# A change to a kernel

A Trainium2 kernel in raw Bass. Each change is traced through the code before it is run; then its result is given, and at the end why.

## The inputs

From the reference program:

~~~python
kernel_name = 'mk_gnn_ffn_d1_gnn_r8_e10ea5'
~~~

The reference program's inputs, by name, type and shape:

~~~text
x: float32 [3750, 256]
src: int32 [120000]
dst: int32 [120000]
edge_type_8: int32 [120000]
L0_gnn_conv_weights: float32 [8, 4, 256, 64]
L0_gnn_attn_l: float32 [8, 4, 64]
L0_gnn_attn_r: float32 [8, 4, 64]
L0_gnn_h_bias: float32 [256]
L0_ffn_Wr: float32 [256, 8]
L0_ffn_br: float32 [8]
L0_ffn_ln_g: float32 [8, 256]
L0_ffn_ln_b: float32 [8, 256]
L0_ffn_W1: float32 [8, 256, 1024]
L0_ffn_b1: float32 [8, 1024]
L0_ffn_W2: float32 [8, 1024, 256]
L0_ffn_b2: float32 [8, 256]
~~~

## The kernel

This version passes the check below. Parts that the changes do not touch are left out, as marked.

~~~python
from contextlib import ExitStack
import numpy as np
import concourse.bass as bass
import concourse.mybir as mybir
F32 = mybir.dt.float32
I32 = mybir.dt.int32
U32 = mybir.dt.uint32
ALU = mybir.AluOpType
ACT = mybir.ActivationFunctionType
AX = mybir.AxisListType
P = 128
N_NODES = 3750
N_EDGES = 120000
D = 256
HEADS = 4
HD = D // HEADS
RELS = 8
EXPERTS = 8
# ... lines 19 to 24 left out
UNIT = 128
BLK = 2
EBLOCKS = -(-N_EDGES // (BLK * UNIT))
# ... lines 28 to 30 left out
GU = GB * BLK
# ... lines 32 to 37 left out
BIG = 1.0e38
# ... lines 39 to 53 left out
def constants():
# ... lines 55 to 60 left out
    c[:, C_IOTA8:C_IOTA8 + RELS] = np.arange(RELS)[None, :]
# ... lines 62 to 88 left out
def mean_var(dve, step, stats, mean, var):
# ... lines 90 to 92 left out
    step(dve.scalar_tensor_tensor(mean, mean, 0.25, mean, ALU.mult, ALU.mult))
    step(dve.scalar_tensor_tensor(var, var, 1.0 / D, mean, ALU.mult, ALU.add))
    step(dve.tensor_tensor(mean, even, odd, ALU.add))
    step(dve.tensor_scalar(mean, mean, 0.5, None, ALU.mult))
def node_stage(nc, sb, x, conv, conv_t, attn, edges, numbers_dram, feats, slots_x, cst_dram):
    with ExitStack() as ctx:
        def t(name, shape, dt=F32):
            return ctx.enter_context(nc.sbuf_tensor(name, shape, dt))
# ... lines 101 to 106 left out
        wext = t("wext", [P, KD, RELS, W])
        wt = t("wt", [P, KD, RELS, D])
        attn_c = t("attn_c", [P, KD, RELS * 2])
        attn_d = t("attn_d", [P, KD, RELS * 2, HEADS])
# ... lines 111 to 117 left out
        frow = t("frow", [P, 2, RELS, FW])
        steps = TILES - 1
        last_i = t("last_i", [LBP, LBJ, 1], I32)
# ... lines 121 to 144 left out
        er_sb, cst, acc = sb["er"], sb["cst"], sb["acc"]
        ident = cst[:, C_ID:C_ID + P]
        feats_tiles = feats.rearrange("(n r) w -> n (r w)", r=RELS)
        x_tiles = x.rearrange("(t p) f -> p t f", p=P)
        last_of = edges[0:EBLOCKS * BLK].rearrange("(p j k) h c e -> p j k h c e", j=LBJ, k=BLK)[:, :, BLK - 1, 0, 0, UNIT - 1:UNIT]
# ... lines 150 to 156 left out
        def evacuate(eng, copy, mine, done, i):
# ... lines 158 to 160 left out
            for n in range(4 * i, 4 * i + 4):
# ... lines 162 to 166 left out
                copy(er_sb[:, i].rearrange("p (h r) -> p r h", r=RELS)[:, 2 * pair:2 * pair + 2],
                     psF[:, n % BUFS, :, FW:W]).then_inc(done, 1)
        with nc.Block() as block:
            @block.sync
            def _(sp):
# ... lines 172 to 177 left out
                for k in range(KD):
                    sp.dma_start(wext[:, k, :, 0:D], conv[k * P:(k + 1) * P, :].rearrange("p (r c) -> p r c", r=RELS)).then_inc(w_in, 16)
# ... lines 180 to 184 left out
                for i in range(TILES):
# ... lines 186 to 190 left out
                    if i == 2:
                        sp.wait_ge(acc_zero, 1)
                        sp.dma_start(slots_x.rearrange("(k p) f -> p k f", p=P),
                                     acc[:, 0:1, 0:D].to_broadcast([P, SLOTS // P, D])).then_inc(slots_zero, 16)
# ... lines 195 to 201 left out
            def _(dve):
# ... lines 203 to 215 left out
                def normalise(i):
                    if i >= 2:
                        dve.wait_ge(xT_ready, i - 1)
                    dve.tensor_scalar(xh[:, i % 2], xs[:, i], mean[:, i:i + 1], rstd[:, i:i + 1],
                                      ALU.subtract, ALU.mult).then_inc(xh_ready, 1)
                def count_blocks():
                    dve.wait_ge(last_in, 32)
                    step(dve.tensor_copy(last_f[:], last_i[:].rearrange("p j o -> p (j o)")))
                    step(dve.tensor_tensor(below[:], last_f[:].unsqueeze(2).to_broadcast([LBP, LBJ, steps]),
                                           cst[0:LBP, C_THR:C_THR + steps].unsqueeze(1).to_broadcast([LBP, LBJ, steps]),
# ... lines 226 to 231 left out
                def place_pairs():
                    dve.wait_ge(placed, 1)
                    flat = sb["pair_tile"][:].rearrange("p g b -> p (g b)")
                    dve.tensor_copy(flat, psW[0:1, 0:GROUPS * GB])
                    step(dve.tensor_tensor(row[:], numbers[0:1], psW[0:1, 0:GROUPS * GB], ALU.subtract))
                    dve.tensor_scalar(sb["pair_row"][:].rearrange("p g b -> p (g b)"), row[:], float(BLK * HEADS), None, ALU.mult)
                    step(dve.tensor_tensor(at_pair[:], psW[:, 0:GROUPS * GB].rearrange("p (g b) -> p g b", b=GB),
                                           cst[:, C_MASKB:C_MASKB + GB].unsqueeze(1).to_broadcast([P, GROUPS, GB]), ALU.mult))
                    step(dve.tensor_reduce(sb["tile_of"][:], at_pair[:], AX.X, ALU.add))
                    step(dve.tensor_scalar(sb["tile_off"][:], sb["tile_of"][:], -float(P), None, ALU.mult))
# ... lines 242 to 245 left out
                for k in range(KD):
                    ins = dve.tensor_tensor(attn_d[:, k], attn_c[:, k].unsqueeze(2).to_broadcast([P, RELS * 2, HEADS]),
                                            cst[:, C_HEAD + k * HEADS:C_HEAD + (k + 1) * HEADS].unsqueeze(1).to_broadcast(
                                                [P, RELS * 2, HEADS]), ALU.mult)
# ... lines 250 to 255 left out
                for k in range(KD):
                    ins = dve.tensor_copy(wext[:, k, :, D:W], psW[:, k * 64:(k + 1) * 64].rearrange("p (r c) -> p r c", r=RELS))
# ... lines 258 to 274 left out
            def _(act):
                def deviation(b):
                    lo, hi = BATCHES[b]
                    act.wait_ge(var_ready, b + 1)
                    act.activation(std[:, lo:hi], std[:, lo:hi], ACT.Sqrt, bias=eps[:]).then_inc(std_ready, 1)
# ... lines 280 to 288 left out
            def _(pe):
                def turn(i):
# ... lines 291 to 293 left out
                    for k in range(KD):
                        ins = pe.transpose(psT[:, k * P:(k + 1) * P], xh[:, i % 2, k * P:(k + 1) * P], ident)
# ... lines 296 to 298 left out
                for k in range(KD):
                    for r in range(RELS):
# ... lines 301 to 331 left out
def edge_stage(nc, sb, edges, feats):
    with ExitStack() as ctx:
        def t(name, shape, dt=F32):
            return ctx.enter_context(nc.sbuf_tensor(name, shape, dt))
        def psum(name, shape):
            return ctx.enter_context(nc.psum_tensor(name, shape, F32))
        def sem(name):
            return ctx.enter_context(nc.semaphore(name))
        cst, acc, er_sb, pair_tile, pair_row = sb["cst"], sb["acc"], sb["er"], sb["pair_tile"], sb["pair_row"]
        ident = cst[:, C_ID:C_ID + P]
        iota = cst[:, C_IOTA:C_IOTA + P]
        masku = cst[:, C_MASKU:C_MASKU + GU]
        selh = cst[:, C_SELH:C_SELH + HEADS]
        selht = cst[0:HEADS, C_SELHT:C_SELHT + P]
        iota8 = cst[:, C_IOTA8:C_IOTA8 + RELS]
# ... lines 347 to 357 stand in the diff
        er_all = t("er_all", [P, GU * RELS * HEADS])
        er_e = t("er_e", [P, GU, HEADS])
        e_sb = t("e_sb", [P, 2, P])
        seg = t("seg", [P, 2, UNIT])
        dn = t("dn", [P, UNIT])
        spread = t("spread", [P, 5, GU])
        lv = t("lv", [HEADS, 8, GU + 1])
        yz = t("yz", [HEADS, 2, GU])
        first_hot = t("first_hot", [HEADS, P])
        phi_log = t("phi_log", [HEADS, 1])
        phi_diag = t("phi_diag", [HEADS, HEADS])
        yz_all = t("yz_all", [P, 2, GU])
        yz_col = t("yz_col", [P, 2])
        phi = t("phi", [P, HEADS])
        BANKS = 3
        psOT = psum("psOT", [P, 512])
        psE = psum("psE", [P, 2, 512])
        psS = psum("psS", [P, 512])
        psA = psum("psA", [P, 512])
        psP = psum("psP", [P, BANKS, 512])
        S_ET, S_LV, S_YZ, S_PHI, S_DT = 0, 128, 288, 352, 356
        SLOTS_Q = GU // QUAD
        LAG = 3
        PQ = QUAD // BLK
        meta_in = [sem("meta_in0"), sem("meta_in1")]
        gath_in = [sem(f"gath_in{r}") for r in range(GBUFS)]
        rows_ready, rowsT_ready, idx_ready = sem("rows_ready"), sem("rowsT_ready"), sem("idx_ready")
        hot_ready, hotT_ready, hotT_copied, er_done = sem("hot_ready"), sem("hotT_ready"), sem("hotT_copied"), sem("er_done")
        e_ready, eT_ready, spread_ready, lv_ready = sem("e_ready"), sem("eT_ready"), sem("spread_ready"), sem("lv_ready")
        yz_ready, yzT_ready, dn_ready, dnT_ready = sem("yz_ready"), sem("yzT_ready"), sem("dn_ready"), sem("dnT_ready")
        exp_ready, scaled, sum_ready, sum_used = sem("exp_ready"), sem("scaled"), sem("sum_ready"), sem("sum_used")
        squared = sem("squared")
        v_step = sem("v_step_edges")
        carrier = sem("carrier")
        edge_rows = edges.rearrange("t h c e -> (t h) (c e)")
        def quads(g):
            if not isinstance(g, int):
                return SLOTS_Q
# ... lines 396 to 398 left out
        def quads_before(g):
            return BASES[g] // PQ if isinstance(g, int) else g * SLOTS_Q
        def landed(g, r, n):
            if isinstance(g, int):
                return 16 * BLK * sum(SIZES[r:g + 1:GBUFS])
            return 16 * BLK * GB * (n + 1)
        def each_period(eng, body, first, last_loop):
            def at(g):
                body(g, g % 2, g % GBUFS, g // GBUFS)
            step = 2 * GBUFS
# ... lines 409 to 411 left out
            with eng.Fori(0, loops) as i:
                for k in range(first, first + step):
                    body(i * step + k, k % 2, k % GBUFS, i * 2 + k // GBUFS)
            for g in range(first + step * loops, GROUPS):
                at(g)
        def there(g):
            return not isinstance(g, int) or 0 <= g < GROUPS
        LAST_LOOP = GROUPS - 4
        with nc.Block() as block:
            @block.sync
            def _(sp):
                def load_meta(g, q):
                    for b in range(GB):
                        r = sp.value_load(pair_row[0:1, bass.ds(g, 1), b], min_val=0, max_val=(CHUNK_ROWS - BLK) * HEADS)
                        sp.dma_start(meta[b * BLK * HEADS:(b + 1) * BLK * HEADS, q],
                                     edge_rows[bass.ds(r, BLK * HEADS), :]).then_inc(meta_in[q], 16)
                load_meta(0, 0)
                load_meta(1, 1)
                def period(g, q, r, n):
                    if there(g + 2):
                        sp.wait_ge(rows_ready, g + 1)
                        load_meta(g + 2, q)
                each_period(sp, period, 1, LAST_LOOP)
            @block.gpsimd
            def _(pool):
                def gather_features(g, q, r, n):
                    wait_apart(pool, idx_ready, g + 1, carrier)
                    for j in range(quads(g)):
                        if not isinstance(g, int) or g >= GBUFS:
# ... lines 441 to 488 stand in the diff
                    k_last, r_last = lv[:, 0], lv[:, 1]
                    go_on, no_go, single, both, m_first, tail = (lv[:, k] for k in range(2, 8))
                    used = SIZES[g] * BLK if isinstance(g, int) else GU
                    dve.wait_ge(lv_ready, g + 1)
                    step(dve.tensor_copy(k_last[:, 1:GU + 1], kl))
                    dve.tensor_scalar(first_hot[:], iota[0:HEADS, :], fp[:, 0:1], None, ALU.is_equal)
                    step(dve.tensor_tensor(go_on[:, 0:GU], kf, k_last[:, 0:GU], ALU.is_equal))
                    dve.tensor_tensor(single[:, 0:GU], kf, k_last[:, 1:GU + 1], ALU.is_equal)
                    step(dve.tensor_scalar(no_go[:, 0:GU], go_on[:, 0:GU], 1.0, BIG, ALU.subtract, ALU.mult))
                    step(dve.tensor_scalar(single[:, 0:GU], single[:, 0:GU], 1.0, BIG, ALU.subtract, ALU.mult))
                    step(dve.tensor_tensor(both[:, 0:GU], no_go[:, 0:GU], single[:, 0:GU], ALU.min))
                    step(dve.tensor_tensor_scan(r_last[:, 1:GU + 1], both[:, 0:GU], ll, r_last[:, 0:1], ALU.add, ALU.max))
                    step(dve.tensor_tensor(m_first[:, 0:GU], r_last[:, 0:GU], no_go[:, 0:GU], ALU.add))
                    step(dve.tensor_tensor(m_first[:, 0:GU], m_first[:, 0:GU], lf, ALU.max))
                    dve.tensor_copy(tail[:, GU - 1:GU], r_last[:, GU:GU + 1])
                    step(dve.tensor_tensor(tail[:, 0:GU - 1], m_first[:, 1:GU], no_go[:, 1:GU], ALU.add))
                    step(dve.tensor_tensor(tail[:, 0:GU - 1], tail[:, 0:GU - 1], r_last[:, 1:GU], ALU.max))
                    step(dve.tensor_tensor_scan(yz[:, 1, ::-1], both[:, GU:0:-1], tail[:, GU - 1::-1], -BIG, ALU.add, ALU.max))
                    step(dve.tensor_tensor(yz[:, 0], yz[:, 1], single[:, 0:GU], ALU.add))
                    step(dve.tensor_tensor(yz[:, 0], yz[:, 0], m_first[:, 0:GU], ALU.max))
                    step(dve.tensor_tensor(phi_log[:], r_last[:, 0:1], yz[:, 0, 0:1], ALU.subtract))
                    step(dve.tensor_tensor(phi_log[:], phi_log[:], go_on[:, 0:1], ALU.mult))
# ... lines 511 to 518 stand in the diff
                    step(dve.tensor_reduce(yz_col[:], yz_all[:], AX.X, ALU.add))
                    step(dve.tensor_tensor_scan(seg[:, 0], fwd, seg[:, 1], yz_col[:, 0:1], ALU.add, ALU.max))
                    step(dve.tensor_tensor_scan(seg[:, 1, ::-1], bwd, seg[:, 0, ::-1], yz_col[:, 1:2], ALU.add, ALU.max))
                    dve.tensor_tensor(dn[:], psS[:, S_ET:S_ET + UNIT], seg[:, 1], ALU.subtract).then_inc(dn_ready, 1)
                def load_tiles(g, j):
                    if j >= quads(g):
                        return None
                    at = []
                    for b in range(PQ * j, PQ * j + PQ):
                        d = dve.value_load(pair_tile[0:1, bass.ds(g, 1), b], min_val=0, max_val=TILES - 1)
                        at.append(acc[:, bass.ds(d, 1), :].rearrange("p a w -> p (a w)"))
                    return at
                def scale(g, r, j):
# ... lines 532 to 534 left out
                    alpha = psA[:, j * QUAD * HEADS:(j + 1) * QUAD * HEADS].rearrange("p (u h) -> p u h", h=HEADS)
                    dve.tensor_tensor(feat, feat, alpha.unsqueeze(3).to_broadcast([P, QUAD, HEADS, HD]),
                                      ALU.mult).then_inc(scaled, 1)
                def add(g, j, into):
                    if j >= quads(g):
                        return
                    for b in range(PQ * j, PQ * j + PQ):
                        dve.wait_ge(sum_ready, pairs_before(g) + b + 1)
                        dve.tensor_tensor(into[b % PQ], into[b % PQ], psP[:, b % BANKS, 0:FW], ALU.add).then_inc(sum_used, 1)
                        dve.wait_ge(sum_used, pairs_before(g) + b + 1)
                def carry_over(g, into):
                    dve.tensor_tensor(into[:, D:FW], into[:, D:FW], phi[:], ALU.mult)
                    feat = into[:, 0:D].rearrange("p (h d) -> p h d", h=HEADS)
                    step(dve.tensor_tensor(feat, feat, phi[:].unsqueeze(2).to_broadcast([P, HEADS, HD]), ALU.mult))
# ... lines 549 to 558 stand in the diff
                def period(g, q, r, n):
                    if not isinstance(g, int) or 1 <= g <= LAST_LOOP + 1:
                        if not prologue:
                            prologue.append(step.base + step.n)
                        step.start(prologue[0] + (g - 1) * STEPS)
                    before, rb = g - 1, (r - 1) % GBUFS
                    sums2, sums3 = load_tiles(before, 2), load_tiles(before, 3)
# ... lines 566 to 572 stand in the diff
                    chain_maxima(g, q)
                    add(before, 4, sums4)
# ... lines 575 to 600 stand in the diff
                for j in range(2, SLOTS_Q):
                    scale(last, r, j + 2)
# ... lines 603 to 609 stand in the diff
                        act.wait_ge(idx_ready, g + 1)
                    if not isinstance(g, int) or g >= 2:
# ... lines 612 to 618 stand in the diff
                                   bias=1.0, scale=-1.0).then_inc(hot_ready, 1)
                def copy(g, j):
                    if j >= quads(g):
# ... lines 622 to 642 stand in the diff
            def _(pe):
                def meta_rows(g):
                    pe.wait_ge(rows_ready, g + 1)
                    for k in range(3):
                        ins = pe.transpose(psS[:, k * P:(k + 1) * P], rows[:, k], ident)
                    ins.then_inc(rowsT_ready, 1)
                def turn(g, q, j):
                    if j >= quads(g):
                        return
                    pe.wait_ge(hot_ready, quads_before(g) + j + 1)
                    if j or not isinstance(g, int) or g > 0:
                        pe.wait_ge(hotT_copied, quads_before(g) + j)
                    for k in range(QUAD):
                        ins = pe.transpose(psOT[:, k * P:(k + 1) * P], hot[:, q, j * QUAD + k], ident)
                    ins.then_inc(hotT_ready, 1)
                def right_logits(g, j):
                    if not 0 <= j < quads(g):
                        return
                    W = RELS * HEADS
                    tables = []
                    for b in range(PQ * j, PQ * j + PQ):
                        d = pe.value_load(pair_tile[0:1, bass.ds(g, 1), b], min_val=0, max_val=TILES - 1)
                        tables.append(er_sb[:, bass.ds(d, 1), :].rearrange("p a c -> p (a c)"))
# ... lines 666 to 669 left out
                                        tables[k // BLK], start=True, stop=True)
                    ins.then_inc(er_done, 1)
                def total(g, q, r, j):
                    if j >= quads(g):
                        return
                    pe.wait_ge(scaled, quads_before(g) + j + 1)
                    for b in range(PQ * j, PQ * j + PQ):
                        if b >= BANKS:
                            pe.wait_ge(sum_used, pairs_before(g) + b - BANKS + 1)
                        elif not isinstance(g, int) or g > 0:
                            pe.wait_ge(sum_used, pairs_before(g))
                        for u in range(b * BLK, (b + 1) * BLK):
# ... lines 682 to 689 stand in the diff
                right_logits(0, SLOTS_Q - 1)
# ... lines 691 to 707 stand in the diff
                              start=True, stop=True).then_inc(lv_ready, 1)
                    slot(2)
                    pe.wait_ge(yz_ready, g + 1)
                    pe.matmul(psS[:, S_PHI:S_PHI + HEADS], first_hot[:], phi_diag[:], start=True, stop=True)
                    pe.matmul(psS[:, S_YZ:S_YZ + 2 * GU], selht, yz[:].rearrange("p y u -> p (y u)"),
                              start=True, stop=True).then_inc(yzT_ready, 1)
                    slot(3)
                    pe.wait_ge(dn_ready, g + 1)
                    pe.transpose(psS[:, S_DT:S_DT + P], dn[:], ident).then_inc(dnT_ready, 1)
                    for s in range(4, SLOTS_Q):
                        slot(s)
                    right_logits(g + 1, SLOTS_Q - 1)
                each_period(pe, period, 1, LAST_LOOP)
                for j in range(LAG, SLOTS_Q):
                    total(GROUPS - 1, (GROUPS - 1) % 2, (GROUPS - 1) % GBUFS, j)
def route_stage(nc, sb, x, bias, wr, br, slots_x):
    with ExitStack() as ctx:
        def t(name, shape, dt=F32):
            return ctx.enter_context(nc.sbuf_tensor(name, shape, dt))
# ... lines 727 to 729 left out
        cst, acc, xs, slot_i, weight = sb["cst"], sb["acc"], sb["xs"], sb["slot_i"], sb["weight"]
        ident = cst[:, C_ID:C_ID + P]
# ... lines 732 to 754 left out
        need_i = t("need_i", [P, EXPERTS], I32)
# ... lines 756 to 762 left out
        slot_col = t("slot_col", [P, 2, 2], I32)
# ... lines 764 to 775 left out
        def tile(ap, i):
            return ap[:, bass.ds(i, 1), :].rearrange("p a f -> p (a f)")
        with nc.Block() as block:
            @block.sync
            def _(sp):
                sp.dma_start(bias_all[:], bias.to_broadcast([P, D])).then_inc(small_in, 16)
                sp.dma_start(wr_sb[:], wr.rearrange("(k p) e -> p k e", p=P)).then_inc(small_in, 16)
                sp.dma_start(br_all[:], br.to_broadcast([P, EXPERTS])).then_inc(small_in, 16)
                sp.dma_start(xs[:], x.rearrange("(t p) f -> p t f", p=P)).then_inc(x_in, 16)
            @block.scalar
            def _(act):
                act.wait_ge(var_ready, 1)
                act.activation(std[:], std[:], ACT.Sqrt, bias=eps[:]).then_inc(std_ready, 1)
# ... lines 789 to 793 left out
                act.activation(std[:], std[:], ACT.Sqrt, bias=eps[:]).then_inc(std_ready, 1)
# ... lines 795 to 797 left out
            def _(pe):
                pe.wait_ge(small_in, 48)
                for i in range(TILES):
# ... lines 801 to 803 left out
                    for k in range(KD):
                        ins = pe.transpose(psT[:, i % 2, k * P:(k + 1) * P], xt[:, i, k * P:(k + 1) * P], ident)
# ... lines 806 to 817 left out
            def _(dve):
# ... lines 819 to 835 left out
                for h in range(HEADS):
                    part = acc[:, :, h * HD:(h + 1) * HD]
                    ins = dve.tensor_tensor(part, part, rden[:, :, h:h + 1].to_broadcast([P, TILES, HD]), ALU.mult)
                step(ins)
                step(dve.tensor_tensor(acc[:, :, 0:D], acc[:, :, 0:D], bias_all[:].unsqueeze(1).to_broadcast([P, TILES, D]), ALU.add))
# ... lines 841 to 843 left out
                with dve.Fori(0, TILES) as i:
                    dve.tensor_scalar(tile(xt, i), tile(xs, i), mean[:, bass.ds(i, 1)], rstd[:, bass.ds(i, 1)],
                                      ALU.subtract, ALU.mult).then_inc(xt_ready, 1)
# ... lines 847 to 850 left out
                step(dve.tensor_tensor(prob[:], psL[:, 0:TE].rearrange("p (t e) -> p t e", e=EXPERTS),
                                       br_all[:].unsqueeze(1).to_broadcast(per), ALU.add))
                step(dve.tensor_reduce(col[:], prob[:], AX.X, ALU.max))
                step(dve.tensor_tensor(prob[:], prob[:], col[:].unsqueeze(2).to_broadcast(per), ALU.subtract))
# ... lines 855 to 858 left out
                step(dve.tensor_tensor(prob[:], prob[:], col[:].unsqueeze(2).to_broadcast(per), ALU.mult))
                iota = cst[:, C_IOTA8:C_IOTA8 + EXPERTS].unsqueeze(1).to_broadcast(per)
                for k, (of, hot) in enumerate(((prob, hot1), (left, hot2))):
                    step(dve.tensor_reduce(top[:, k], of[:], AX.X, ALU.max))
                    step(dve.tensor_tensor(work[:], of[:], top[:, k].unsqueeze(2).to_broadcast(per), ALU.not_equal))
                    step(dve.scalar_tensor_tensor(work[:], work[:], float(EXPERTS), iota, ALU.mult, ALU.add))
                    step(dve.tensor_reduce(col[:], work[:], AX.X, ALU.min))
                    step(dve.tensor_tensor(hot[:], iota, col[:].unsqueeze(2).to_broadcast(per), ALU.is_equal))
                    if k == 0:
                        step(dve.scalar_tensor_tensor(left[:], hot1[:], -2.0, prob[:], ALU.mult, ALU.add))
                step(dve.tensor_tensor(col[:], top[:, 0], top[:, 1], ALU.add))
                step(dve.reciprocal(col[:], col[:]))
                dve.tensor_tensor(weight[:], top[:], col[:].unsqueeze(1).to_broadcast([P, 2, TILES]), ALU.mult)
# ... lines 872 to 875 left out
                step(dve.tensor_tensor_scan(upto[:].rearrange(flat), keep[:].rearrange(flat), psC[:, 1, 0:TE], 0.0, ALU.mult, ALU.add))
# ... lines 877 to 880 left out
                step(dve.tensor_scalar(need[:], need[:], float(SLOT_TILE), None, ALU.mult))
                step(dve.tensor_tensor_scan(ends[:], ones[:, 0:EXPERTS], need[:], 0.0, ALU.mult, ALU.add))
# ... lines 883 to 885 left out
                step(dve.tensor_tensor(place[:], place[:], base[:].unsqueeze(2).to_broadcast([P, EXPERTS, TILES]), ALU.add))
                for k, hot in enumerate((hot1, hot2)):
                    step(dve.tensor_tensor(work[:], hot[:], place[:].rearrange("p e t -> p t e"), ALU.mult))
                    step(dve.tensor_reduce(slot_f[:, k], work[:], AX.X, ALU.add))
                step(dve.tensor_copy(slot_i[:], slot_f[:]))
                step(dve.tensor_tensor(done[:], ends[0:1].unsqueeze(1).to_broadcast([1, SLOT_TILES, EXPERTS]),
                                       cst[0:1, C_SLOT:C_SLOT + SLOT_TILES].unsqueeze(2).to_broadcast([1, SLOT_TILES, EXPERTS]), ALU.is_le))
                step(dve.tensor_reduce(owner[:], done[:], AX.X, ALU.add))
                step(dve.tensor_scalar(owner[:], owner[:], float(EXPERTS - 1), None, ALU.min))
                step(dve.tensor_copy(sb["expert_of"][:], owner[:]))
                def to_send(at, q):
                    dve.tensor_copy(slot_col[:, q], slot_i[:, :, bass.ds(at, 1)].rearrange("p k a -> p (k a)"))
                    dve.tensor_scalar(xn[:, q], tile(xt, at), mean[:, bass.ds(at, 1)], rstd[:, bass.ds(at, 1)],
                                      ALU.subtract, ALU.mult).then_inc(xn_ready, 1)
# ... lines 900 to 906 left out
            def _(pool):
                with pool.Fori(0, TILES // 2) as i:
                    for q in range(2):
                        wait_apart(pool, xn_ready, i * 2 + q + 1, carrier)
                        for k in range(2):
                            pool.indirect_dma_start(slots_x, bass.IndirectOffsetOnAxis(ap=slot_col[:, q, k:k + 1], axis=0),
# ... lines 913 to 915 left out
def expert_stage(nc, sb, experts1, experts2, b2, slots_x, slots_y):
    with ExitStack() as ctx:
        def t(name, shape, dt=F32):
            return ctx.enter_context(nc.sbuf_tensor(name, shape, dt))
# ... lines 920 to 926 left out
        ident = sb["cst"][:, C_ID:C_ID + P]
# ... lines 928 to 959 left out
        with nc.Block() as block:
            @block.sync
            def _(sp):
                def expert(s):
                    return sp.value_load(sb["expert_of"][0:1, bass.ds(s, 1)], min_val=0, max_val=EXPERTS - 1)
                def load_rows(s, q):
                    sp.dma_start(xrow[:, q], slots_x[bass.ds(s * SLOT_TILE, SLOT_TILE), :].rearrange(
                        "(j p) f -> p j f", p=P)).then_inc(x_in[q], 16)
                def load_first(e, q):
                    sp.dma_start(w1buf[:, q], experts1[bass.ds(e * P, P), :]).then_inc(w1_in[q], 16)
                def load_second(e, q):
                    sp.dma_start(w2buf[:, q], experts2[bass.ds(e * P, P), :]).then_inc(w2_in[q], 16)
                    sp.dma_start(b2_all[:, q], b2[bass.ds(e, 1), :].to_broadcast([P, D])).then_inc(w2_in[q], 16)
# ... lines 973 to 982 left out
                def body(s, q, has_next, has_after):
# ... lines 984 to 993 left out
                    sp.dma_start(slots_y[bass.ds(s * SLOT_TILE, SLOT_TILE), :].rearrange("(j p) f -> p j f", p=P),
# ... lines 995 to 999 left out
            def _(pe):
                def turn(s, q, first=False):
# ... lines 1002 to 1004 left out
                    for k in range(KD):
                        for j in range(HALVES):
                            ins = pe.transpose(psX[:, q, k * SLOT_TILE + j * P:k * SLOT_TILE + (j + 1) * P],
                                               xrow[:, q, j, k * P:(k + 1) * P], ident)
# ... lines 1009 to 1040 left out
            def _(act):
                act.sem_inc(h_used, H_CREDIT)
                def body(s, q, has_next, has_after):
                    act.wait_ge(y_copied, s * HALVES - HALVES + Y_CREDIT)
                    for m in range(KH):
                        if m % MG == 0:
                            act.wait_ge(h_ready, s * GROUPS_H + m // MG + 1)
                        act.activation(hT[:, q, m], psH[:, bank(q, m // MG), (m % MG) * SLOT_TILE:(m % MG + 1) * SLOT_TILE],
                                       ACT.Gelu, bias=w1buf[:, q, E1_B1 + m:E1_B1 + m + 1]).then_inc(h_used, 1)
                each_tile(act, body)
            @block.vector
            def _(dve):
# ... lines 1053 to 1055 left out
                def affine(s, q, first=False):
# ... lines 1057 to 1060 left out
                    for k in range(KD):
                        ins = dve.tensor_scalar(xeT[:, q, k], psX[:, q, k * SLOT_TILE:(k + 1) * SLOT_TILE],
                                                w1buf[:, q, E1_G + k:E1_G + k + 1], w1buf[:, q, E1_B + k:E1_B + k + 1],
                                                ALU.mult, ALU.add)
# ... lines 1065 to 1076 left out
def combine_stage(nc, sb, slots_y, out):
    with ExitStack() as ctx:
        xs, weight = sb["xs"], sb["weight"]
        slot_col = ctx.enter_context(nc.sbuf_tensor("slot_col_c", [P, 4, 2], I32))
# ... lines 1081 to 1088 left out
        with nc.Block() as block:
            @block.gpsimd
            def _(pool):
                with pool.Fori(0, WHOLE) as i:
                    for q in range(2):
                        at = i * 2 + q
                        pool.wait_ge(summed, at + 1)
                        pool.tensor_copy(slot_col[:, q], sb["slot_i"][:, :, bass.ds(at, 1)].rearrange(
                            "p k a -> p (k a)")).then_inc(copied, 1)
                        wait_apart(pool, copied, at + 1, carrier)
                        for k in range(2):
                            pool.indirect_dma_start(ys[:, q, k], None, slots_y, bass.IndirectOffsetOnAxis(
                                ap=slot_col[:, q, k:k + 1], axis=0)).then_inc(landed[q], 16)
            @block.vector
            def _(dve):
                dve.sem_inc(summed, 2)
                with dve.Fori(0, WHOLE) as i:
                    for q in range(2):
                        at = i * 2 + q
                        row = xs[:, bass.ds(at, 1), :].rearrange("p a f -> p (a f)")
                        dve.wait_ge(landed[q], i * 32 + 32)
                        dve.scalar_tensor_tensor(row, ys[:, q, 0], weight[:, 0, bass.ds(at, 1)], row,
                                                 ALU.mult, ALU.add).then_inc(half, 1)
                        dve.wait_ge(half, at + 1)
                        dve.scalar_tensor_tensor(row, ys[:, q, 1], weight[:, 1, bass.ds(at, 1)], row,
                                                 ALU.mult, ALU.add).then_inc(summed, 1)
            @block.sync
            def _(sp):
                with sp.Fori(0, TILES) as i:
                    sp.wait_ge(summed, i + 3)
                    sp.dma_start(out[bass.ds(i * P, P), :], xs[:, bass.ds(i, 1), :].rearrange("p a f -> p (a f)")).then_inc(stored, 16)
                sp.wait_ge(stored, 16 * TILES)
def build(nc, ins, out):
    feats = nc.dram_tensor("feats", (ROWS * RELS, FW), F32, kind="Internal").ap()
    slots_x = nc.dram_tensor("slots_x", (SLOTS, D), F32, kind="Internal").ap()
    slots_y = nc.dram_tensor("slots_y", (SLOTS, D), F32, kind="Internal").ap()
    with ExitStack() as ctx:
        def keep(name, shape, dt=F32):
            return ctx.enter_context(nc.sbuf_tensor(name, shape, dt))
        sb = {
            "cst": keep("cst", [P, C_W]),
            "er": keep("er", [P, TILES, RELS * HEADS]),
            "acc": keep("acc", [P, TILES, FW]),
            "tile_of": keep("tile_of", [P, GROUPS]),
            "tile_off": keep("tile_off", [P, GROUPS]),
            "pair_tile": keep("pair_tile", [1, GROUPS, GB], I32),
            "pair_row": keep("pair_row", [1, GROUPS, GB], I32),
            "slot_i": keep("slot_i", [P, 2, TILES], I32),
            "weight": keep("weight", [P, 2, TILES]),
            "expert_of": keep("expert_of", [1, SLOT_TILES], I32),
        }
        node_stage(nc, sb, ins["x"], ins["conv"], ins["conv_t"], ins["attn"], ins["edges"], ins["numbers"], feats, slots_x,
                   ins["consts"])
        edge_stage(nc, sb, ins["edges"], feats)
        sb["xs"] = keep("xs", [P, TILES, D])
        route_stage(nc, sb, ins["x"], ins["bias"], ins["wr"], ins["br"], slots_x)
        expert_stage(nc, sb, ins["experts1"], ins["experts2"], ins["b2"], slots_x, slots_y)
        combine_stage(nc, sb, slots_y, out)
def kernel(x, src, dst, edge_type_8, L0_gnn_conv_weights, L0_gnn_attn_l, L0_gnn_attn_r, L0_gnn_h_bias, L0_ffn_Wr,
# ... lines 1148 to 1150 left out
    def padded(a, rows, fill=0):
        a = np.asarray(a)
        return np.concatenate([a, np.full((rows - a.shape[0],) + a.shape[1:], fill, a.dtype)])
    def chunks(a, fill):
        return padded(a, CHUNK_ROWS * UNIT, fill).reshape(CHUNK_ROWS, UNIT)
# ... lines 1156 to 1160 left out
    arrays = {
        "x": padded(x, ROWS),
        "edges": np.repeat(np.stack([chunks(dst, ROWS), chunks(src, 0), chunks(edge_type_8, 0)], 1)[:, None], HEADS, 1),
        "conv": np.asarray(L0_gnn_conv_weights).transpose(2, 0, 1, 3).reshape(D, RELS * D),
        "conv_t": np.asarray(L0_gnn_conv_weights).transpose(1, 3, 0, 2).reshape(D, RELS * D),
        "attn": np.stack([np.asarray(L0_gnn_attn_l).reshape(RELS, D), np.asarray(L0_gnn_attn_r).reshape(RELS, D)], 1).reshape(
            RELS * 2, D).T,
        "bias": np.asarray(L0_gnn_h_bias).reshape(1, D),
# ... lines 1169 to 1178 left out
    ins = {name: nc.dram_tensor(f"in_{name}", a.shape, mybir.dt.from_np(a.dtype), kind="ExternalInput").ap()
           for name, a in arrays.items()}
# ... lines 1181 to 1184 left out
~~~

## The check

Each version is built for the chip and then run in the instruction-level simulator with its race detector on. The run must end, and the outputs must be finite and agree with the reference within bounds. A version can fail by a data race, a semaphore race, a deadlock, NaN or inf, wrong values, a read of memory that it has not written, or a refusal by the build. The simulator fills memory that was never written with NaN and refuses most reads of bytes that still belong to an earlier tile.

## Change 1, to the kernel above

~~~diff
--- before.py
+++ after.py
@@ -347,11 +347,11 @@
         GBUFS = 3
         meta = t("meta", [P, 2, 3 * UNIT], I32)
         rows = t("rows", [P, 3, UNIT])
-        reset = t("reset", [P, 2, UNIT + 1])
-        cat = t("cat", [P, 2, 5])
-        idxT = t("idxT", [P, 2, GU], I32)
-        ndlT = t("ndlT", [P, 2, GU])
-        typeT = t("typeT", [P, 2, GU, RELS])
+        reset = t("reset", [P, GBUFS, UNIT + 1])
+        cat = t("cat", [P, GBUFS, 5])
+        idxT = t("idxT", [P, GBUFS, GU], I32)
+        ndlT = t("ndlT", [P, GBUFS, GU])
+        typeT = t("typeT", [P, GBUFS, GU, RELS])
         gath = t("gath", [P, GBUFS, GU, FW])
         hot = t("hot", [P, 2, GU, P])
         hotT = t("hotT", [P, 2, QUAD * P])
@@ -441,48 +441,48 @@
                             wait_apart(pool, sum_ready, pairs_before(g - GBUFS) + PQ * j + PQ, carrier)
                         for u in range(j * QUAD, (j + 1) * QUAD):
                             pool.indirect_dma_start(gath[:, r, u], None, feats,
-                                                    bass.IndirectOffsetOnAxis(ap=idxT[:, q, u:u + 1], axis=0)).then_inc(gath_in[r], 16)
+                                                    bass.IndirectOffsetOnAxis(ap=idxT[:, r, u:u + 1], axis=0)).then_inc(gath_in[r], 16)
                 each_period(pool, gather_features, GBUFS, GROUPS - 3)
             @block.vector
             def _(dve):
                 step = Chain(dve, v_step)
-                def meta_rows(g, q):
+                def meta_rows(g, q, r):
                     dve.wait_ge(meta_in[q], 8 * GB * g + 16 * GB - 8 * GB * q)
                     dst, src, typ = (meta[:, q, k * UNIT:(k + 1) * UNIT] for k in range(3))
                     dve.scalar_tensor_tensor(rows[:, 0], src, float(RELS), typ, ALU.mult, ALU.add)
                     dve.tensor_copy(rows[:, 2], typ)
                     dve.tensor_scalar(rows[:, 1], dst, sb["tile_off"][:, bass.ds(g, 1)], None, ALU.add).then_inc(rows_ready, 1)
                     dve.wait_ge(rows_ready, g + 1)
-                    dve.tensor_scalar(cat[:, q, 2:4], rows[:, 1, 0:UNIT:UNIT - 1], 64.0, sb["tile_of"][:, bass.ds(g, 1)],
+                    dve.tensor_scalar(cat[:, r, 2:4], rows[:, 1, 0:UNIT:UNIT - 1], 64.0, sb["tile_of"][:, bass.ds(g, 1)],
                                       ALU.mult, ALU.add)
-                    dve.tensor_copy(cat[:, q, 4:5], rows[:, 1, 0:1])
-                    dve.memset(reset[:, q, 0:UNIT + 1:UNIT], 0.0)
-                    step(dve.tensor_tensor(reset[:, q, 1:UNIT], rows[:, 1, 1:UNIT], rows[:, 1, 0:UNIT - 1], ALU.not_equal))
-                    dve.tensor_scalar(reset[:, q, 1:UNIT], reset[:, q, 1:UNIT], -BIG, None, ALU.mult)
-                def meta_columns(g, q):
+                    dve.tensor_copy(cat[:, r, 4:5], rows[:, 1, 0:1])
+                    dve.memset(reset[:, r, 0:UNIT + 1:UNIT], 0.0)
+                    step(dve.tensor_tensor(reset[:, r, 1:UNIT], rows[:, 1, 1:UNIT], rows[:, 1, 0:UNIT - 1], ALU.not_equal))
+                    dve.tensor_scalar(reset[:, r, 1:UNIT], reset[:, r, 1:UNIT], -BIG, None, ALU.mult)
+                def meta_columns(g, r):
                     dve.wait_ge(rowsT_ready, g + 1)
-                    step(dve.tensor_tensor(typeT[:, q], psS[:, 2 * P:3 * P:HEADS].unsqueeze(2).to_broadcast([P, GU, RELS]),
+                    step(dve.tensor_tensor(typeT[:, r], psS[:, 2 * P:3 * P:HEADS].unsqueeze(2).to_broadcast([P, GU, RELS]),
                                            iota8.unsqueeze(1).to_broadcast([P, GU, RELS]), ALU.is_equal))
-                    dve.tensor_copy(idxT[:, q], psS[:, 0:P:HEADS])
-                    dve.tensor_scalar(ndlT[:, q], psS[:, P:2 * P:HEADS], -1.0, None, ALU.mult).then_inc(idx_ready, 1)
-                def pick_right(g, q):
+                    dve.tensor_copy(idxT[:, r], psS[:, 0:P:HEADS])
+                    dve.tensor_scalar(ndlT[:, r], psS[:, P:2 * P:HEADS], -1.0, None, ALU.mult).then_inc(idx_ready, 1)
+                def pick_right(g, r):
                     dve.wait_ge(er_done, quads_before(g) + quads(g))
                     all4 = er_all[:].rearrange("p (u h r) -> p u h r", u=GU, r=RELS)
                     step(dve.tensor_tensor(all4, psE[:].rearrange("p b (u h r) -> p (b u) h r", r=RELS, h=HEADS),
-                                           typeT[:, q].unsqueeze(2).to_broadcast([P, GU, HEADS, RELS]), ALU.mult))
+                                           typeT[:, r].unsqueeze(2).to_broadcast([P, GU, HEADS, RELS]), ALU.mult))
                     step(dve.tensor_reduce(er_e[:], all4, AX.X, ALU.add))
                 def logits(g, r, n):
                     dve.wait_ge(gath_in[r], landed(g, r, n))
                     e0 = e_sb[:, 0].rearrange("p (u h) -> p u h", h=HEADS)
                     step(dve.tensor_tensor(e0, gath[:, r, :, D:FW], er_e[:], ALU.add))
                     dve.scalar_tensor_tensor(e_sb[:, 1], e_sb[:, 0], SLOPE, e_sb[:, 0], ALU.mult, ALU.max).then_inc(e_ready, 1)
-                def chunk_maxima(g, q):
-                    fwd, bwd = reset[:, q, 0:UNIT], reset[:, q, UNIT:0:-1]
+                def chunk_maxima(g, r):
+                    fwd, bwd = reset[:, r, 0:UNIT], reset[:, r, UNIT:0:-1]
                     dve.wait_ge(eT_ready, g + 1)
                     step(dve.tensor_tensor_scan(seg[:, 0], fwd, psS[:, S_ET:S_ET + UNIT], -BIG, ALU.add, ALU.max))
                     step(dve.tensor_tensor_scan(seg[:, 1, ::-1], bwd, seg[:, 0, ::-1], -BIG, ALU.add, ALU.max))
-                    step(dve.tensor_copy(cat[:, q, 0:2], seg[:, 1, 0:UNIT:UNIT - 1]))
-                    dve.tensor_tensor(spread[:], cat[:, q].unsqueeze(2).to_broadcast([P, 5, GU]),
+                    step(dve.tensor_copy(cat[:, r, 0:2], seg[:, 1, 0:UNIT:UNIT - 1]))
+                    dve.tensor_tensor(spread[:], cat[:, r].unsqueeze(2).to_broadcast([P, 5, GU]),
                                       masku.unsqueeze(1).to_broadcast([P, 5, GU]), ALU.mult).then_inc(spread_ready, 1)
                 def chain_maxima(g, q):
                     lf, ll, kf, kl, fp = (psS[0:HEADS, S_LV + k * GU:S_LV + (k + 1) * GU] for k in range(5))
@@ -511,8 +511,8 @@
                     dve.tensor_scalar(phi_diag[:], ident[0:HEADS, 0:HEADS], phi_log[:], None, ALU.mult).then_inc(yz_ready, 1)
                     dve.tensor_copy(k_last[:, 0:1], k_last[:, used:used + 1])
                     step(dve.tensor_copy(r_last[:, 0:1], r_last[:, used:used + 1]))
-                def shifts(g, q):
-                    fwd, bwd = reset[:, q, 0:UNIT], reset[:, q, UNIT:0:-1]
+                def shifts(g, r):
+                    fwd, bwd = reset[:, r, 0:UNIT], reset[:, r, UNIT:0:-1]
                     dve.wait_ge(yzT_ready, g + 1)
                     step(dve.tensor_tensor(yz_all[:], psS[:, S_YZ:S_YZ + 2 * GU].rearrange("p (y u) -> p y u", y=2),
                                            masku.unsqueeze(1).to_broadcast([P, 2, GU]), ALU.mult))
@@ -549,10 +549,9 @@
                 dve.memset(lv[:, 0, 0:1], -1.0)
                 step(dve.memset(lv[:, 1, 0:1], -BIG))
                 step(dve.memset(lv[:, 5, GU:GU + 1], 0.0))
-                meta_rows(0, 0)
-                meta_columns(0, 0)
-                meta_rows(1, 1)
-                meta_columns(1, 1)
+                for g in range(GBUFS):
+                    meta_rows(g, g % 2, g)
+                    meta_columns(g, g)
                 pick_right(0, 0)
                 STEPS = 29
                 prologue = []
@@ -566,7 +565,7 @@
                     logits(g, r, n)
                     add(before, 2, sums2)
                     scale(before, rb, 4)
-                    chunk_maxima(g, q)
+                    chunk_maxima(g, r)
                     add(before, 3, sums3)
                     scale(before, rb, 5)
                     sums4 = load_tiles(before, 4)
@@ -575,26 +574,26 @@
                     scale(before, rb, 6)
                     scale(before, rb, 7)
                     sums5, sums6 = load_tiles(before, 5), load_tiles(before, 6)
-                    shifts(g, q)
+                    shifts(g, r)
                     add(before, 5, sums5)
                     add(before, 6, sums6)
                     dve.wait_ge(exp_ready, g + 1)
                     scale(g, r, 0)
                     sums7, sums0 = load_tiles(before, 7), load_tiles(g, 0)
-                    if there(g + 2):
-                        meta_rows(g + 2, q)
+                    if there(g + 3):
+                        meta_rows(g + 3, 1 - q, r)
                     add(before, 7, sums7)
                     carry_over(g, sums0[0])
                     scale(g, r, 1)
                     sums1 = load_tiles(g, 1)
-                    if there(g + 2):
-                        meta_columns(g + 2, q)
+                    if there(g + 3):
+                        meta_columns(g + 3, r)
                     add(g, 0, sums0)
                     scale(g, r, 2)
                     add(g, 1, sums1)
                     scale(g, r, 3)
                     if there(g + 1):
-                        pick_right(g + 1, 1 - q)
+                        pick_right(g + 1, (r + 1) % GBUFS)
                     assert isinstance(g, int) or step.n == STEPS, step.n
                 each_period(dve, period, 1, LAST_LOOP)
                 last, r = GROUPS - 1, (GROUPS - 1) % GBUFS
@@ -603,7 +602,7 @@
                     add(last, j, load_tiles(last, j))
             @block.scalar
             def _(act):
-                def one_hot(g, q, j):
+                def one_hot(g, q, r, j):
                     if j >= quads(g):
                         return
                     if j == 0:
@@ -612,7 +611,7 @@
                         act.wait_ge(sum_ready, pairs_before(g - 2) + PQ * j + PQ)
                     for k in range(QUAD):
                         u = j * QUAD + k
-                        ins = act.activation(hot[:, q, u], iota, ACT.Square, bias=ndlT[:, q, u:u + 1])
+                        ins = act.activation(hot[:, q, u], iota, ACT.Square, bias=ndlT[:, r, u:u + 1])
                     ins.then_inc(squared, 1)
                     act.wait_ge(squared, quads_before(g) + j + 1)
                     act.activation(hot[:, q, j * QUAD:(j + 1) * QUAD], hot[:, q, j * QUAD:(j + 1) * QUAD], ACT.Relu,
@@ -622,21 +621,21 @@
                         return
                     act.wait_ge(hotT_ready, quads_before(g) + j + 1)
                     act.copy(hotT[:, j % 2], psOT[:]).then_inc(hotT_copied, 1)
-                def both(g, q, js):
+                def both(g, q, r, js):
                     for j in js:
-                        one_hot(g, q, j)
+                        one_hot(g, q, r, j)
                         if j:
                             copy(g, j - 1)
-                both(0, 0, range(SLOTS_Q))
+                both(0, 0, 0, range(SLOTS_Q))
                 copy(0, SLOTS_Q - 1)
                 def period(g, q, r, n):
-                    both(g + 1, 1 - q, range(5))
+                    both(g + 1, 1 - q, (r + 1) % GBUFS, range(5))
                     act.wait_ge(dnT_ready, g + 1)
                     act.activation(phi[:], psS[:, S_PHI:S_PHI + HEADS], ACT.Exp)
                     act.activation(psA[:, 0:P], psS[:, S_DT:S_DT + P], ACT.Exp)
                     act.activation(gath[:, r, :, D:FW], psS[:, S_DT:S_DT + P].rearrange("p (u h) -> p u h", h=HEADS),
                                    ACT.Exp).then_inc(exp_ready, 1)
-                    both(g + 1, 1 - q, range(5, SLOTS_Q))
+                    both(g + 1, 1 - q, (r + 1) % GBUFS, range(5, SLOTS_Q))
                     copy(g + 1, SLOTS_Q - 1)
                 each_period(act, period, 1, LAST_LOOP)
             @block.tensor
@@ -682,8 +681,8 @@
                             ins = pe.matmul(psP[:, b % BANKS, 0:FW], hot[:, q, u], gath[:, r, u],
                                             start=u % BLK == 0, stop=u % BLK == BLK - 1)
                         ins.then_inc(sum_ready, 1)
-                meta_rows(0)
-                meta_rows(1)
+                for g in range(GBUFS):
+                    meta_rows(g)
                 for j in range(SLOTS_Q):
                     turn(0, 0, j)
                     right_logits(0, j - 1)
@@ -691,17 +690,16 @@
                 def period(g, q, r, n):
                     def slot(s):
                         turn(g + 1, 1 - q, s)
-                        if s == 0:
-                            pe.wait_ge(e_ready, g + 1)
-                            pe.transpose(psS[:, S_ET:S_ET + P], e_sb[:, 1], ident).then_inc(eT_ready, 1)
                         right_logits(g + 1, s - 1)
-                        if s == 5 and there(g + 2):
-                            meta_rows(g + 2)
+                        if s == 5 and there(g + 3):
+                            meta_rows(g + 3)
                         if s < SLOTS_Q - LAG:
                             total(g - 1, 1 - q, (r - 1) % GBUFS, s + LAG)
                         else:
                             total(g, q, r, s - (SLOTS_Q - LAG))
                     slot(0)
+                    pe.wait_ge(e_ready, g + 1)
+                    pe.transpose(psS[:, S_ET:S_ET + P], e_sb[:, 1], ident).then_inc(eT_ready, 1)
                     slot(1)
                     pe.wait_ge(spread_ready, g + 1)
                     pe.matmul(psS[0:HEADS, S_LV:S_LV + 5 * GU], selh, spread[:].rearrange("p k u -> p (k u)"),
~~~

### Trace

1. Diff in order.
- `reset`, `cat`, `idxT`, `ndlT`, `typeT` grow from 2 to `GBUFS` = 3 slots. `meta` stays at 2 slots and `rows` at 1.
- Pool gathers index through `idxT[:, r, ...]`.
- DVE `meta_rows(g, q, r)` takes `meta` by q and `cat`/`reset` by r. `meta_columns`, `pick_right`, `chunk_maxima` and `shifts` use r.
- The DVE prologue handles groups 0, 1, 2. The period prepares g+3 under `there(g + 3)`, with `meta` slot 1-q and slot r, and `pick_right(g + 1, (r + 1) % GBUFS)`.
- ACT `one_hot`/`both` receive r for `ndlT`, while `hot` keeps q.
- The PE prologue does three `meta_rows`, and slot 5 does `meta_rows(g + 3)`. The transpose of `e_sb` moves from inside slot 0, before `total(g - 1, ..., 3)`, to after it.

2. Space. Growth is 516 + 20 + 128 + 128 + 1024 = 1816 bytes per partition. The large items are `gath` 3*32*260*4 = 99840, `hot` 32768, and `acc` about 31200. With the other printed tensors the edge stage comes to about 157 KB and the persistent set to about 42 KB. The Trainium skill's SBUF page leaves about 208 KiB (212992 bytes) usable, so roughly 13 KB remains. `C_W` is not printed, but the named constants amount to a few KB at most.

3. Slot arithmetic. For g' = g+3, g' % 2 = 1-q and g' % 3 = r. In the loop, k runs 1..6 with q = k%2 and r = k%3 as Python ints, and i*6 keeps both residues. At g=1, group 4 uses meta slot 0 and r=1. At g=6, group 9 uses meta slot 1 and r=0. `pick_right(g+1)` at g=2 uses slot 0, group 3's slot. ACT's `(r + 1) % GBUFS` agrees.

4. Does the DVE prologue hang on group 2's metadata? `meta_rows(2, 0, 2)` waits meta_in[0] >= 16*GB + 16*GB = 32*GB, which is two loads. SP issues `load_meta(2, 0)` in its period 0 once rows_ready >= 1, which `meta_rows(0,...)` supplies. Period 0 must be run by the left-out lines 409-411; the DVE code's special case for g outside `1 <= g` fits that. Group 3, q=1: 24*GB + 16*GB - 8*GB = 32*GB, loads 1 and 3. SP loads 3 after rows_ready >= 2, already reached in the prologue. In general SP loads g+3 after rows_ready >= g+2, which does not depend on period g.

5. Can a `meta` load overwrite unread data, or confuse `meta_in`? `load_meta(g+2, q)` follows rows_ready >= g+1, incremented by the last instruction of DVE that reads `meta` for g. DVE is strict FIFO, and that instruction is issued after the wait on `meta_in[q]`. Only one load set per slot is ever pending, so a later load's increments cannot meet an earlier wait.

6. Single `rows` buffer. DVE `meta_rows(g+3)` overwrites it after `meta_columns(g+2)` waited on rowsT_ready >= g+3. In the prologue group 2's write follows `meta_columns(1)`'s wait rowsT_ready >= 2. PE increments that on its last transpose, so its reads are over.

7. Slots overwritten three groups later, all inside period g.
- `idxT[r]`: `logits(g)` first waits `gath_in[r]` at `landed(g, r, n)`, so every gather using those indices has finished.
- `ndlT[r]`: read by ACT `one_hot(g)` in its period g-1. DVE waits `exp_ready, g + 1` before the rewrite, and that Exp is issued after them on strict-FIFO ACT.
- `typeT[r]`: `pick_right(g)` ran in DVE period g-1 under `step`.
- `reset[r]`: last read in `shifts(g, r)`, whose scans are both stepped, before `meta_rows(g+3)`.
- `cat[r]`: last read by the `spread` product; `lv_ready >= g+1` is waited afterwards.

8. First readers. `reset[2]` and `cat[2]` come from the prologue and are read in period 2. The unstepped `* -BIG` write is followed by the stepped `typeT` instruction and many later waits. `idxT[0]` for group 3 is written in period 0, and Pool waits idx_ready >= 4.

9. The index of g+3 is now ready a period sooner, so may the gather overwrite live `gath[r]`? `gather_features` at g+3 also waits sum_ready >= pairs_before(g) + 2j + 2. Quad j's total has then read `gath[:, r, u]`. Before that, `scale(g, r, j)` had finished (`scaled`) and ACT's write of columns D:FW had finished (`exp_ready`). `logits(g)` is earlier still, so its wait on `gath_in[r]` has passed before new increments begin. The formerly implicit lateness is not needed.

10. psS, columns 0:384 for metadata against S_ET 0, S_LV 128, S_YZ 288, S_PHI 352, S_DT 356. PE `meta_rows(g+3)` waits rows_ready >= g+4. DVE gives that after `shifts(g)` read S_ET and S_YZ and after exp_ready >= g+1, so ACT's reads of S_PHI and S_DT are over. The next PE write to psS is the `e_sb` transpose, needing e_ready >= g+2, which follows `meta_columns(g+3)` on DVE. In the prologue, rows_ready >= 3 follows `meta_columns(1)`. The bank has no two engines in it at once.

11. Does the moved transpose make a cycle? `total(g-1, ..., 3)` handles pairs 6 and 7, waiting scaled for quad 3 (DVE end of period g-1) and sum_used pairs 4 and 5. Count 5 comes from `add(before, 2, ...)`, pair 4, in DVE period g. That add stands after `logits(g)` but before `chunk_maxima(g, r)`, which is the one that waits eT_ready. It needs sum_ready of pairs 4 and 5, from `total(g-1, 2)` in PE slot 7 of period g-1. So PE passes, then transposes, then DVE continues; `add(before, 3)` comes after `chunk_maxima` and needs only what PE has already issued. At g=0 there is no preceding group and `logits(0)` needs only gathers. `e_sb` is not rewritten until after eT_ready, so the later read is safe.

12. ACT against PE. `turn(g+1, 1-q, 4)` needs `one_hot(g+1, 4)`, which needs `total(g-1, 4)`, done in slot 1. `one_hot(g+1, 3)` needs `total(g-1, 3)` in slot 0. The range(5) part comes before the wait for dnT_ready and holds all that PE slots 0..3, which come before the `dn` transpose, need.

13. Step numbering. A full period still holds one metadata step in rows and one in columns, so 29 stands. The added prologue steps enter `prologue[0]`, captured at g=1. Restart applies through g = LAST_LOOP+1 = GROUPS-3, and all periods up to GROUPS-4 have `there(g+3)` true. GROUPS-3 is the first with 27 steps, and GROUPS-2 is not restarted. This meets the boundary exactly.

14. Loop bound. In the loop `there` is always true. The loop's greatest g is at most GROUPS-4 if the left-out count honours its argument, giving g+3 <= GROUPS-1. With 498 pairs, GB=16 and GROUPS=32, the loop covers 1..24, reaching 27. PE and DVE agree on the condition in the tail, so rows_ready and rowsT_ready waits pair up to GROUPS.

15. Weighing. The riskiest new access is Pool's earlier gather into `gath[:, r]`, closed by `wait_apart(pool, sum_ready, pairs_before(g - GBUFS) + PQ * j + PQ, carrier)`. The moved transpose is closed by `add(before, 2, sums2)` standing before `chunk_maxima(g, r)`. No fault is left, and the version should pass; the residual doubt lies in the left-out lines of `each_period` and the exact space total.

Verdict before the run: it passes the check (chance of passing: 91 in 100).

### Result

The version passed the check. It also gave the right result on a Trainium2 chip.

## Why change 1 passed

A near version failed with a data race:

~~~text
PsumBankConflict: PSUM bank conflict (core 0): DVE READ(psA) and the earlier PE WRITE(psA) both use PSUM bank 4, partitions 0-31, and nothing orders them: the earlier instruction is PE instruction #740 and engine DVE is only synchronized with PE instructions through #728.
Prior Instruction I-15178 :  PE Matmult out=[dt.float32@psA_set+384:[[512, 128], [1, 128]]] in=[dt.float32@cst_set:[[693, 128], [1, 128]], dt.float32@rows_set+256:[[384, 128], [1, 128]]] start_tensor_calc=True stop_tensor_calc=True is_transpose=True tile_size=(128, 128) tile_position=(0, 0)  update:S[rowsT_ready]++1
[cut]
~~~

From that version to this one (the hunks that bear on the fault; 9 others are left out):

~~~diff
--- before.py
+++ after.py
@@ -377,5 +377,4 @@
         psP = psum("psP", [P, BANKS, 512])
         S_ET, S_LV, S_YZ, S_PHI, S_DT = 0, 128, 288, 352, 356
-        S_META = P
         SLOTS_Q = GU // QUAD
         LAG = 3
@@ -461,15 +460,15 @@
                     step(dve.tensor_tensor(reset[:, r, 1:UNIT], rows[:, 1, 1:UNIT], rows[:, 1, 0:UNIT - 1], ALU.not_equal))
                     dve.tensor_scalar(reset[:, r, 1:UNIT], reset[:, r, 1:UNIT], -BIG, None, ALU.mult)
-                def meta_columns(g, q):
+                def meta_columns(g, r):
                     dve.wait_ge(rowsT_ready, g + 1)
-                    step(dve.tensor_tensor(typeT[:, q], psA[:, S_META + 2 * P:S_META + 3 * P:HEADS].unsqueeze(2).to_broadcast([P, GU, RELS]),
+                    step(dve.tensor_tensor(typeT[:, r], psS[:, 2 * P:3 * P:HEADS].unsqueeze(2).to_broadcast([P, GU, RELS]),
                                            iota8.unsqueeze(1).to_broadcast([P, GU, RELS]), ALU.is_equal))
-                    dve.tensor_copy(idxT[:, q], psA[:, S_META:S_META + P:HEADS])
-                    dve.tensor_scalar(ndlT[:, q], psA[:, S_META + P:S_META + 2 * P:HEADS], -1.0, None, ALU.mult).then_inc(idx_ready, 1)
-                def pick_right(g, q):
+                    dve.tensor_copy(idxT[:, r], psS[:, 0:P:HEADS])
+                    dve.tensor_scalar(ndlT[:, r], psS[:, P:2 * P:HEADS], -1.0, None, ALU.mult).then_inc(idx_ready, 1)
+                def pick_right(g, r):
                     dve.wait_ge(er_done, quads_before(g) + quads(g))
                     all4 = er_all[:].rearrange("p (u h r) -> p u h r", u=GU, r=RELS)
                     step(dve.tensor_tensor(all4, psE[:].rearrange("p b (u h r) -> p (b u) h r", r=RELS, h=HEADS),
-                                           typeT[:, q].unsqueeze(2).to_broadcast([P, GU, HEADS, RELS]), ALU.mult))
+                                           typeT[:, r].unsqueeze(2).to_broadcast([P, GU, HEADS, RELS]), ALU.mult))
                     step(dve.tensor_reduce(er_e[:], all4, AX.X, ALU.add))
                 def logits(g, r, n):
@@ -565,6 +564,4 @@
                     sums2, sums3 = load_tiles(before, 2), load_tiles(before, 3)
                     logits(g, r, n)
-                    if there(g + 2):
-                        meta_rows(g + 2, q, (r + 2) % GBUFS)
                     add(before, 2, sums2)
                     scale(before, rb, 4)
@@ -573,6 +570,4 @@
                     scale(before, rb, 5)
                     sums4 = load_tiles(before, 4)
-                    if there(g + 2):
-                        meta_columns(g + 2, q)
                     chain_maxima(g, q)
                     add(before, 4, sums4)
@@ -586,8 +581,12 @@
                     scale(g, r, 0)
                     sums7, sums0 = load_tiles(before, 7), load_tiles(g, 0)
+                    if there(g + 3):
+                        meta_rows(g + 3, 1 - q, r)
                     add(before, 7, sums7)
                     carry_over(g, sums0[0])
                     scale(g, r, 1)
                     sums1 = load_tiles(g, 1)
+                    if there(g + 3):
+                        meta_columns(g + 3, r)
                     add(g, 0, sums0)
                     scale(g, r, 2)
@@ -645,5 +644,5 @@
                     pe.wait_ge(rows_ready, g + 1)
                     for k in range(3):
-                        ins = pe.transpose(psA[:, S_META + k * P:S_META + (k + 1) * P], rows[:, k], ident)
+                        ins = pe.transpose(psS[:, k * P:(k + 1) * P], rows[:, k], ident)
                     ins.then_inc(rowsT_ready, 1)
                 def turn(g, q, j):
@@ -693,4 +692,6 @@
                         turn(g + 1, 1 - q, s)
                         right_logits(g + 1, s - 1)
+                        if s == 5 and there(g + 3):
+                            meta_rows(g + 3)
                         if s < SLOTS_Q - LAG:
                             total(g - 1, 1 - q, (r - 1) % GBUFS, s + LAG)
@@ -700,6 +701,4 @@
                     pe.wait_ge(e_ready, g + 1)
                     pe.transpose(psS[:, S_ET:S_ET + P], e_sb[:, 1], ident).then_inc(eT_ready, 1)
-                    if there(g + 2):
-                        meta_rows(g + 2)
                     slot(1)
                     pe.wait_ge(spread_ready, g + 1)
~~~

The metadata transposes could most easily have broken, because all of their target shares one PSUM bank with other traffic.

The near version wrote them to `psA[:, S_META + k * P:S_META + (k + 1) * P]`. The message's PE instruction is the third: output at `psA_set+384` (128 + 256) and input at `rows_set+256`. DVE had released it with `meta_rows(g + 2, ...)`. It then ran `scale(before, rb, 4)` and `scale(before, rb, 5)`, which read alpha from `psA`, before `meta_columns(g + 2, q)` waited on `rowsT_ready`. The unnamed DVE read is likely one of these. Disjoint columns do not help: the message and the PSUM page both judge by bank and partitions.

Here the transposes write `psS[:, k * P:(k + 1) * P]`. DVE releases them with `meta_rows(g + 3, 1 - q, r)`, after `shifts(g, r)` and `dve.wait_ge(exp_ready, g + 1)`, so the DVE and ACT reads of `psS` for this group are over. Until `dve.wait_ge(rowsT_ready, g + 1)` inside `meta_columns`, DVE touches only `psP`, `psA` and SBUF. The next `psS` transpose waits on `e_ready`, which follows those column reads on DVE. The late release by itself does not need three slots: the kernel before change 1 released group g+2 at the same place with two. Change 1 prepares group g+3 there, a period further ahead, while the results of g+1 are still to be read, so `idxT`, `ndlT` and `typeT` have three slots and are indexed by r.

The trace in hindsight. Step 10 decided it, naming the `psS` readers and the waits on both sides; steps 7 and 11 closed slot reuse and the moved transpose.

Step 11 is false in "sum_used pairs 4 and 5". For b = 6 and 7 with `BANKS = 3`, the waits are for counts 4 and 5 above `pairs_before`, thus zero-based pairs 3 and 4. Its conclusion stands, since pair 4 is added by `add(before, 2, sums2)`.

Steps 4 and 14 rested on the left-out part of `each_period`, and step 2 on an unprinted `C_W`; the message's `cst` stride is 693 elements. The pass settles that the build fits and the loop boundary works.

To carry over. When PE output moves in time or to another PSUM tensor, list every other engine's access to that whole bank between the semaphore that releases the write and the wait on its completion, even for disjoint columns.
